# A change to a kernel

A Trainium2 kernel in raw Bass. Each change is traced through the code before it is run; then its result is given, and at the end why.

## The inputs

From the reference program:

~~~python
kernel_name = 'mk_metaformer_d1_conv_nchw128_r2_2fcd9e'
~~~

The reference program's inputs, by name, type and shape:

~~~text
x: float32 [4, 64, 32, 32]
L0_conv_offset_w: float32 [18, 64, 3, 3]
L0_conv_offset_b: float32 [18]
L0_conv_mask_w: float32 [9, 64, 3, 3]
L0_conv_mask_b: float32 [9]
L0_conv_weight: float32 [64, 64, 3, 3]
L0_conv_bn_gamma: float32 [64]
L0_conv_bn_beta: float32 [64]
L0_conv_bn_mean: float32 [64]
L0_conv_bn_var: float32 [64]
L0_ffn_sigma: float32 [16]
L0_ffn_phi: float32 [2048, 16]
L0_ffn_M_u: float32 [4, 3, 64, 64]
L0_ffn_M_phi_plus: float32 [4, 16, 64, 64]
L0_ffn_M_phi_minus: float32 [4, 16, 64, 64]
L0_ffn_log_weights: float32 [4]
L0_ffn_gumbel: float32 [4]
~~~

## The kernel

This version passes the check below. Parts that the changes do not touch are left out, as marked.

~~~python
import numpy as np
import concourse.bass as bass
from concourse import mybir
from contextlib import ExitStack
F32, F16, I32 = mybir.dt.float32, mybir.dt.float16, mybir.dt.int32
ALU, ACT, AX = mybir.AluOpType, mybir.ActivationFunctionType, mybir.AxisListType
P = 128
B, C, H, W = 4, 64, 32, 32
T = H * W
BP = B // 2
NJ = T // (2 * P)
NQ = BP * NJ
NR = 2 * NQ
BLK = 4
TAPS = 9
NOFF = 3 * TAPS
NCH = 32
ROW = 4 * C
SIDE = H + 1
PH, PW = H + 2, W + 2
K = 16
HALF = T // 2
BRANCHES = 4
HLEN = HALF + 2
HPAD = P + 2
HROW = HPAD + HALF + 2
START = 2
LN1_EPS, LN2_EPS, BN_EPS = 1e-6, 1e-5, 1e-5
U_SCALE = 32.0
PHI_SCALE = 256.0
NSLOT = 4
SEGS = [(0, HALF // 8), (HALF // 8, HALF // 4), (HALF // 4, HALF // 2), (HALF // 2, HALF)]
RSQRT_SEED = float(0x5F3759DF)
TAP_HALVES = (range(0, 5), range(5, 9))
NCOL = P + 1
WARM_UP = 6
PASSES = [(n, tuple(range(n % NJ + 1))) for n in range(NQ - 1)] + [(NQ - 1, tuple(range(NJ - 1))), (NQ - 1, (NJ - 1,))]
def metaformer_kernel(nc, x, offset_w, offset_b, mask_w, mask_b, weight, gamma, beta, mean, var,
                      sigma, phi, m_u, m_plus, m_minus, log_weights, gumbel, ident_in, grid_in, first_row_in, out):
    ctx = ExitStack()
    with ctx:
        def sb(name, shape, dt=F32):
            return ctx.enter_context(nc.sbuf_tensor(name, shape, dt))
        def sem(name):
            return ctx.enter_context(nc.semaphore(name))
        def dram(name, shape, dt=F32):
            return nc.dram_tensor(name, shape, dt, kind="Internal").ap()
        def ap(a, offset, dims):
            return bass.AP(a.tensor, offset, dims)
        padded = dram("padded", [B, PH, PW, C])
        table = [dram(f"corner_table{i}", [2 * SIDE * SIDE, ROW]) for i in range(BP)]
# ... lines 52 to 54 left out
        ident, swap = ident_swap[:, 0, :], ident_swap[:, 1, :]
# ... lines 56 to 59 left out
        ones = sb("ones", [K, P])
# ... lines 61 to 64 left out
        w_raw = sb("w_raw", [C, C * TAPS])
        w_scaled = sb("w_scaled", [C, TAPS * C])
        w_main = sb("w_main", [P, 5, C])
        bn_col = sb("bn_col", [C, 2])
        bn_row = sb("bn_row", [P, 4, C])
        x_both = sb("x_both", [P, 2 * BP * T])
        x_ch = x_both[:, 0:BP * T].rearrange("c (b t) -> c b t", b=BP)
# ... lines 72 to 88 left out
        G = sb("G", [P, BLK, TAPS, ROW])
        V = sb("V", [P, 2, TAPS * C])
# ... lines 91 to 96 left out
        st2 = sb("st2", [P, 6, 2])
# ... lines 98 to 102 left out
        phi_sb = sb("phi_sb", [P, NJ, 2, K])
        f_max = sb("f_max", [K, 4])
        f_rows = sb("f_rows", [K, 2, 2, HROW], F16)
        f_diag = sb("f_diag", [K, K])
        sig = sb("sig", [P, 4, K])
        f_scale = sb("f_scale", [P, K])
# ... lines 109 to 119 left out
        bank = [ctx.enter_context(nc.psum_tensor(f"bank{i}", [P, 512], F32)) for i in range(8)]
        conv_ps, acc_ps = bank[0:2], bank[2:4]
        val_ps, tail_ps, off_ps = bank[4:6], bank[6], bank[7]
        y_ps = tail_ps[:, 256:256 + 2 * C]
        s_x = [sem(f"s_x{i}") for i in range(BP)]
        s_ident, s_const, s_woff, s_w, s_bn, s_phi, s_mats, s_small = (
            sem(n) for n in ("s_ident", "s_const", "s_woff", "s_w", "s_bn", "s_phi", "s_mats", "s_small"))
# ... lines 127 to 131 left out
        woff_ready, woff_turned, woff_copied = sem("woff_ready"), sem("woff_turned"), sem("woff_copied")
        w_ready, w_turned, w_copied = sem("w_ready"), sem("w_turned"), sem("w_copied")
        phi_turned, f_rows_ready, f_rows_stored = sem("phi_turned"), sem("f_rows_ready"), sem("f_rows_stored")
        diag_ready, f_scale_ready, f_scale_done = sem("diag_ready"), sem("f_scale_ready"), sem("f_scale_done")
# ... lines 136 to 154 left out
        N_SMALL = 3
        block = ctx.enter_context(nc.Block())
        @block.sync
        def _(sp):
            sp.dma_start(ident_swap[:], ident_in).then_inc(s_ident, 16)
            for bp in range(BP):
                sp.dma_start(x_ch[:, bp, :], ap(x, bp * 2 * C * T, [[T, P], [1, T]])).then_inc(s_x[bp], 16)
            sp.dma_start(w_off_raw[0:2 * TAPS, :], ap(offset_w, 0, [[C * TAPS, 2 * TAPS], [1, C * TAPS]])).then_inc(s_woff, 16)
            sp.dma_start(w_off_raw[2 * TAPS:NOFF, :], ap(mask_w, 0, [[C * TAPS, TAPS], [1, C * TAPS]])).then_inc(s_woff, 16)
# ... lines 164 to 166 left out
            sp.dma_start(off_bias[:, 2 * TAPS:NOFF], ap(mask_b, 0, [[0, P], [1, TAPS]])).then_inc(s_const, 16)
            sp.dma_start(sig[:, 0, :], ap(sigma, 0, [[0, P], [1, K]])).then_inc(s_small, 16)
            sp.dma_start(br[:, 0, :], ap(log_weights, 0, [[0, P], [1, BRANCHES]])).then_inc(s_small, 16)
            sp.dma_start(br[:, 1, :], ap(gumbel, 0, [[0, P], [1, BRANCHES]])).then_inc(s_small, 16)
# ... lines 171 to 176 left out
            for col in (0, PW - 1):
                sp.dma_start(ap(padded, edge + col * C, [[PH * edge, B], [edge, H], [1, C]]),
                             zeros[:, 0:C]).then_inc(border_stored, 16)
            sp.dma_start(phi_sb[:], ap(phi, 0, [[2 * K, P], [2 * P * K, NJ], [1, 2 * K]])).then_inc(s_phi, 16)
            sp.wait_ge(border_stored, 16 * (2 * B + 2))
            def store_table(bp):
                sp.wait_ge(n_ready, bp + 1)
                for j in range(NJ):
                    for b2 in range(2):
                        b = 2 * bp + b2
                        dst = ap(padded, ((b * PH + 1 + H - 8 * (j + 1)) * PW + 1) * C, [[edge, 8], [2 * C, 16], [1, 2 * C]])
                        sp.dma_start(dst, n_store[:, 4 * bp + j, b2, :, :]).then_inc(padded_stored[bp], 16)
                sp.wait_ge(padded_stored[bp], 16 * 2 * NJ)
                for b2 in range(2):
                    for cy in range(2):
# ... lines 192 to 194 left out
            def load_matrices():
                for i, m in enumerate((m_plus, m_minus)):
                    for kh in range(2):
                        for r in range(BRANCHES):
                            sp.dma_start(m_raw[C * kh:C * kh + C, r, i, :, :],
                                          ap(m, (r * K + 8 * kh) * C * C, [[C, C], [C * C, 8], [1, C]])).then_inc(s_mats, 16)
                for half in range(2):
                    for r in range(BRANCHES):
                        sp.dma_start(mu_raw[C * half:C * half + C, r, :],
                                      ap(m_u, r * 3 * C * C, [[C, C], [C * C, 3], [1, C]])).then_inc(s_mats, 16)
# ... lines 205 to 218 left out
            for m, (n, j2s) in enumerate(PASSES):
                ncol = 2 + P * (n % NJ - j2s[0] + 1)
                seg0, nseg = unit_ranges(n % NJ)
                with sp.Fori(0, 2) as i:
                    for kk in range(8):
                        slot = kk % NSLOT
                        sp.wait_ge(filt_used[slot], START + 4 * m + 2 * i + kk // NSLOT)
                        k = 8 * i + kk
                        sp.dma_start(ring_h[:, slot].rearrange("s p h c -> s (p h) c")[:, :, 0:ncol],
                                     ap(hankel, k * 4 * HROW + HPAD - 2 - (P - 1), [[1, P], [HROW, 4], [1, ncol]])
                                     ).then_inc(filt_loaded[slot], 16)
                        sp.dma_start(ring_m[:, slot, 0:(3 * nseg - 1) * C],
                                     ap(mix_d, k * C * 12 * C + seg0 * 3 * C, [[C, 2], [12 * C, C], [1, (3 * nseg - 1) * C]])
                                     ).then_inc(filt_loaded[slot], 16)
        @block.gpsimd
        def _(pool):
            pool.memset(zeros[:], 0.0).then_inc(zeroed, 1)
            pool.memset(n_pad[:], 0.0)
            pool.memset(w_off[:], 0.0).then_inc(zeroed, 1)
            pool.memset(uT[:, :, :, 0:1], 0.0).then_inc(zeroed, 1)
            for bp in range(BP):
                pool.wait_ge(table_stored[bp], 16 * 4)
                with pool.Fori(0, NJ // 2) as i:
                    for h in range(2):
                        q = 4 * bp + 2 * i + h
                        pool.wait_ge(idx_ready, q + 1)
                        for k in range(BLK):
                            pool.wait_ge(v_ready[k % 2], START + 2 * q + k // 2 - 1)
                            pool.sem_inc(pool_marks, 1)
                            for tap in range(TAPS):
                                pool.indirect_dma_start(
                                    G[:, k, tap, :], None, table[bp],
                                    bass.IndirectOffsetOnAxis(ap=idx[:, h, k, tap:tap + 1], axis=0)
                                ).then_inc(gathered[k], 16)
        @block.vector
        def _(dve):
            steps = [0]
            def chain(ins):
                steps[0] += 1
                ins.then_inc(dve_step, 1)
                dve.wait_ge(dve_step, steps[0])
            def rsqrt(y, v, t):
                link(dve.tensor_scalar(t.bitcast(I32), v.bitcast(I32), 1, None, ALU.logical_shift_right))
                link(dve.tensor_scalar(y.bitcast(I32), t.bitcast(I32), -1.0, RSQRT_SEED, ALU.mult, ALU.add))
                for _ in range(3):
                    link(dve.scalar_tensor_tensor(t, y, -0.5, y, ALU.mult, ALU.mult))
                    link(dve.tensor_tensor(t, t, v, ALU.mult))
                    link(dve.scalar_tensor_tensor(y, t, 1.5, y, ALU.add, ALU.mult))
# ... lines 267 to 272 left out
            for bp in range(BP):
                dve.wait_ge(s_x[bp], 16)
                dve.tensor_copy(x_rev[:, bp, :], x_ch[:, bp, ::-1]).then_inc(x_reversed, 1)
            dve.wait_ge(s_woff, 32)
            raw = w_off_raw[:].rearrange("o (c t) -> o t c", t=TAPS)
# ... lines 278 to 281 left out
            for bp in range(BP):
# ... lines 283 to 297 left out
                last.then_inc(n_ready, 1)
            def offsets(bp):
                dve.wait_ge(off_turned, bp + 1)
                for b2 in range(2):
                    dst = offs[:, 4 * bp:4 * bp + 4, b2::2, :].rearrange("s (g j) p n -> s g (j p) n", g=2)
                    src = off_ps[:, 256 * b2:256 * b2 + 256].rearrange("s (m g n) -> s g m n", m=4, g=2)
                    last = dve.tensor_tensor(dst, grid[:].rearrange("s (g m) n -> s g m n", g=2), src[:, :, :, 0:NOFF], ALU.subtract)
                last.then_inc(off_copied, 1)
            def masks(bp):
                m = mask[:, 4 * bp:4 * bp + 4].rearrange("s q k t -> s (q k t)")
                dve.wait_ge(mask_exp, bp + 1)
                link(dve.tensor_scalar(m, m, 1.0, None, ALU.add))
                link(dve.reciprocal(m, m))
            def positions(q, slot):
                o = offs[:, q] if isinstance(q, int) else offs[:, bass.ds(q, 1)].rearrange("s o k n -> s (o k) n")
                mk = mask[:, q] if isinstance(q, int) else mask[:, bass.ds(q, 1)].rearrange("s o k n -> s (o k) n")
                pk = pos[:].rearrange("s k t a -> s k (t a)")
                link(dve.tensor_scalar(pk, o[:, :, 0:2 * TAPS], 0.0, float(H + 1), ALU.max, ALU.min))
                link(dve.tensor_copy(pos_i[:], pos[:]))
                link(dve.tensor_tensor(corner[:], pos_i[:], pos[:], ALU.is_gt))
                link(dve.tensor_tensor(corner[:], pos_i[:], corner[:], ALU.subtract))
                link(dve.tensor_scalar(corner[:], corner[:], float(H), None, ALU.min))
                dve.tensor_tensor(frac[:], pos[:], corner[:], ALU.subtract)
                link(dve.scalar_tensor_tensor(idx_f[:], corner[:, :, :, 0], float(SIDE), corner[:, :, :, 1], ALU.mult, ALU.add))
                dve.tensor_tensor(idx[:, slot], idx_f[:], first_row[:].unsqueeze(2).broadcast_to([P, BLK, TAPS]), ALU.add
                                  ).then_inc(idx_ready, 1)
                link(dve.tensor_scalar(anti[:], frac[:], -1.0, 1.0, ALU.mult, ALU.add))
                dve.tensor_tensor(my[:, 0], mk, anti[:, :, :, 0], ALU.mult)
                link(dve.tensor_tensor(my[:, 1], mk, frac[:, :, :, 0], ALU.mult))
                for cy in range(2):
                    dve.tensor_tensor(wts[:, slot, :, :, 2 * cy], my[:, cy], anti[:, :, :, 1], ALU.mult)
                    last = dve.tensor_tensor(wts[:, slot, :, :, 2 * cy + 1], my[:, cy], frac[:, :, :, 1], ALU.mult)
                link(last)
            dve.wait_ge(s_small, 16 * N_SMALL)
            link(dve.tensor_tensor(br[:, 2, :], br[:, 0, :], br[:, 1, :], ALU.add))
            link(dve.tensor_reduce(br[:, 3, 0:1], br[:, 2, :], AX.X, ALU.max))
            dve.tensor_scalar(br[:, 4, :], br[:, 2, :], br[:, 3, 0:1], None, ALU.subtract).then_inc(br_ready, 1)
            for r in range(BRANCHES):
                dve.memset(br[:, 8, r:r + 1], float(BRANCHES - r))
            rsqrt(sig[:, 1, :], sig[:, 0, :], sig[:, 2, :])
            link(dve.tensor_tensor(sig[:, 1, :], sig[:, 1, :], sig[:, 0, :], ALU.mult))
            offsets(0)
            masks(0)
            positions(0, 0)
            dve.wait_ge(s_w, 16)
            dve.wait_ge(s_bn, 16 * 6)
            bn = bn_row[C:C + 1]
            tmp = expo[C:C + 1]
            link(dve.tensor_scalar(bn_col[:, 1:2], bn_col[:, 1:2], BN_EPS, None, ALU.add))
            rsqrt(st2[0:C, 0, 0:1], bn_col[:, 1:2], st2[0:C, 1, 0:1])
            link(dve.tensor_tensor(bn_col[:, 0:1], bn_col[:, 0:1], st2[0:C, 0, 0:1], ALU.mult))
            dve.tensor_scalar(w_scaled[:].rearrange("o (t c) -> o t c", t=TAPS),
                              w_raw[:].rearrange("o (c t) -> o t c", t=TAPS), bn_col[:, 0:1], None, ALU.mult
                              ).then_inc(w_ready, 1)
            link(dve.tensor_scalar(bn[:, 3, :], bn[:, 3, :], BN_EPS, None, ALU.add))
            rsqrt(tmp[:, 0, :], bn[:, 3, :], tmp[:, 1, :])
            link(dve.tensor_tensor(bn[:, 0, :], bn[:, 0, :], tmp[:, 0, :], ALU.mult))
            link(dve.tensor_tensor(bn[:, 2, :], bn[:, 2, :], bn[:, 0, :], ALU.mult))
            dve.tensor_tensor(w_main[C:C + 1, 4, :], bn[:, 1, :], bn[:, 2, :], ALU.subtract).then_inc(w_ready, 1)
            dve.wait_ge(br_exp, 1)
            link(dve.reciprocal(br[:, 3, 2:3], br[:, 3, 1:2]))
            link(dve.tensor_scalar(br[:, 6, :], br[:, 5, :], br[:, 3, 2:3], None, ALU.mult))
            link(dve.tensor_reduce(br[:, 3, 3:4], br[:, 6, :], AX.X, ALU.max))
            link(dve.scalar_tensor_tensor(br[:, 7, :], br[:, 6, :], br[:, 3, 3:4], br[:, 8, :], ALU.is_ge, ALU.mult))
            link(dve.tensor_reduce(br[:, 3, 0:1], br[:, 7, :], AX.X, ALU.max))
            link(dve.tensor_scalar(br[:, 7, :], br[:, 7, :], br[:, 3, 0:1], None, ALU.is_equal))
            link(dve.tensor_tensor(br[:, 7, :], br[:, 7, :], br[:, 6, :], ALU.subtract))
            link(dve.tensor_tensor(br[:, 9, :], br[:, 7, :], br[:, 6, :], ALU.add))
            for r in range(BRANCHES):
                for sign in range(2):
                    last = dve.tensor_scalar(w_diag[:, r, sign, :], ident, br[:, 9, r:r + 1], 1.0 - 2.0 * sign, ALU.mult, ALU.mult)
            last.then_inc(w_diag_ready, 1)
            dve.wait_ge(phi_turned, 1)
            for par in range(2):
                last = dve.tensor_reduce(f_max[:, 2 + par:3 + par], bank[par][0:K, :], AX.X, ALU.max, apply_absolute_value=True)
            link(last)
            link(dve.tensor_tensor(f_max[:, 0:1], f_max[:, 2:3], f_max[:, 3:4], ALU.max))
            link(dve.tensor_scalar(f_max[:, 0:1], f_max[:, 0:1], 1e-30, 1.0 / PHI_SCALE, ALU.max, ALU.mult))
            link(dve.reciprocal(f_max[:, 1:2], f_max[:, 0:1]))
            for par in range(2):
                row = f_rows[:, par, :, HPAD:HPAD + HALF]
                link(dve.tensor_scalar(row[:, 0, :], bank[par][0:K, :], f_max[:, 1:2], None, ALU.mult))
                last = dve.scalar_tensor_tensor(row[:, 1, :], bank[par][0:K, :], f_max[:, 1:2], row[:, 0, :], ALU.mult, ALU.subtract)
            last.then_inc(f_rows_ready, 1)
            link(dve.reciprocal(f_max[:, 2:3], f_max[:, 1:2]))
            dve.tensor_scalar(f_diag[:], ident[0:K, 0:K], f_max[:, 2:3], None, ALU.mult).then_inc(diag_ready, 1)
            rsqrt(sig[:, 3, :], sig[:, 1, :], sig[:, 2, :])
            link(dve.tensor_tensor(sig[:, 3, :], sig[:, 3, :], sig[:, 1, :], ALU.mult))
            dve.wait_ge(f_scale_ready, 1)
            dve.scalar_tensor_tensor(f_scale[:], bank[4][:, 0:K], 1.0 / U_SCALE, sig[:, 3, :], ALU.mult, ALU.mult
                                     ).then_inc(f_scale_done, 1)
            def weigh(q, slot, p, b2):
                k = 2 * p + b2
                dve.wait_ge(gathered[k], 16 * TAPS * (q + 1))
                g = G[:, k].rearrange("s t (n c) -> s (t n) c", c=C)
                w = wts[:, slot, k].rearrange("s t n -> s (t n)").unsqueeze(2).broadcast_to([P, 4 * TAPS, C])
                link(dve.tensor_tensor(g, g, w, ALU.mult))
                link(dve.tensor_tensor(G[:, k, :, 0:2 * C], G[:, k, :, 0:2 * C], G[:, k, :, 2 * C:4 * C], ALU.add))
                if b2 == 0:
                    dve.wait_ge(val_turned, START + 2 * q + p)
                dve.tensor_tensor(V[:, b2].rearrange("s (t c) -> s t c", c=C), G[:, k, :, 0:C], G[:, k, :, C:2 * C], ALU.add
                                  ).then_inc(v_ready[b2], 1)
            def finish(q, p):
                r = 2 * q + p
                xs = x_tok[:, bass.ds(q, 1), p].rearrange("s o b c -> s (o b) c")
                x2 = x2_tok[:, bass.ds(r, 1)].rearrange("s o b c -> s (o b) c")
                hi = u_hi[:, bass.ds(q, 1), :, p].rearrange("s o b c -> s (o b) c")
                lo = u_lo[:, bass.ds(q, 1), :, p].rearrange("s o b c -> s (o b) c")
                u = u_tok[:].rearrange("s (b c) -> s b c", b=2)
                dve.wait_ge(y_exp, r + 1)
                link(dve.tensor_scalar(expo[:], expo[:], 1.0, None, ALU.add))
                link(dve.reciprocal(sil[:], expo[:]))
                dve.tensor_tensor(sil[:], y_ps.rearrange("s (b c) -> s b c", b=2), sil[:], ALU.mult).then_inc(y_used, 1)
                dve.wait_ge(y_used, START + r + 1)
                link(dve.tensor_tensor(x2, xs, sil[:], ALU.add))
                dve.sem_inc(dve_marks, 1)
                link(dve.tensor_reduce(st2[:, 0, :], x2, AX.X, ALU.add))
                link(dve.tensor_scalar(st2[:, 1, :], st2[:, 0, :], 1.0 / C, None, ALU.mult))
                link(dve.tensor_tensor(cen[:], x2, st2[:, 1, :].unsqueeze(2).broadcast_to([P, 2, C]), ALU.subtract))
                link(dve.tensor_tensor(sq[:], cen[:], cen[:], ALU.mult))
                link(dve.tensor_reduce(st2[:, 2, :], sq[:], AX.X, ALU.add))
                link(dve.tensor_scalar(st2[:, 3, :], st2[:, 2, :], 1.0 / C, LN2_EPS, ALU.mult, ALU.add))
                rsqrt(st2[:, 4, :], st2[:, 3, :], st2[:, 5, :])
                dve.wait_ge(u_turned, START + r)
                link(dve.tensor_tensor(u, cen[:],
                                       st2[:, 4, :].unsqueeze(2).broadcast_to([P, 2, C]), ALU.mult))
                link(dve.tensor_scalar(hi, u, U_SCALE, None, ALU.mult))
                dve.scalar_tensor_tensor(lo, u, U_SCALE, hi, ALU.mult, ALU.subtract).then_inc(u_ready, 1)
            def quarter(q, slot, last=False):
                if not last:
                    positions(q + 1, 1 - slot)
                weigh(q, slot, 1, 0)
                finish(q, 0)
                weigh(q, slot, 1, 1)
                if not last:
                    weigh(q + 1, 1 - slot, 0, 0)
                finish(q, 1)
                if not last:
                    weigh(q + 1, 1 - slot, 0, 1)
            offsets(1)
            masks(1)
            weigh(0, 0, 0, 0)
            weigh(0, 0, 0, 1)
            quarter(0, 0)
            per_loop = LINKS_PER_QUARTER * 2
            with dve.Fori(0, NQ // 2 - 1) as i:
                at0 = steps[0]
                def link(ins, i=i, at0=at0):
                    steps[0] += 1
                    ins.then_inc(dve_step, 1)
                    dve.wait_ge(dve_step, steps[0] + per_loop * i)
                quarter(2 * i + 1, 1)
                quarter(2 * i + 2, 0)
                assert steps[0] - at0 == per_loop, (steps[0] - at0)
            steps[0] += per_loop * (NQ // 2 - 2)
            link = chain
            quarter(NQ - 1, 1, last=True)
        @block.scalar
        def _(act):
            act.dma_start(w_raw[:], ap(weight, 0, [[C * TAPS, C], [1, C * TAPS]])).then_inc(s_w, 16)
            for i, v in enumerate((gamma, var)):
                act.dma_start(bn_col[:, i:i + 1], ap(v, 0, [[1, C], [1, 1]])).then_inc(s_bn, 16)
            for i, v in enumerate((gamma, beta, mean, var)):
                act.dma_start(bn_row[C:C + 1, i, :], ap(v, 0, [[C, 1], [1, C]])).then_inc(s_bn, 16)
            for s in (u_copied, *conv_copied):
                act.sem_inc(s, START)
            for g in range(4):
                bp, jj = divmod(g, 2)
                act.wait_ge(x_turned, g + 1)
                act.copy(x_tok[:, 4 * bp + 2 * jj:4 * bp + 2 * jj + 2].rearrange("s q p b c -> s (q p b c)"),
                         bank[g][:]).then_inc(x_copied, 1)
            act.wait_ge(woff_turned, 1)
            act.wait_ge(zeroed, 2)
            act.copy(w_off[:, :, 0:NOFF], bank[6][:, 0:TAPS * NOFF].rearrange("c (t n) -> c t n", t=TAPS)).then_inc(woff_copied, 1)
            def lay_out_normalised(bp):
                for jj in range(2):
                    act.wait_ge(n_turned, 2 * bp + jj + 1)
                    for p in range(2):
                        last = act.copy(n_pad[:, bp, 17 - 16 * jj:33 - 16 * jj, 2 - p:2 - p + W - 1:2],
                                        bank[2 + jj][:, 256 * p:256 * p + 256].rearrange("c (y x) -> c y x", x=16))
                    last.then_inc(n_copied, 1)
            def lay_out_offsets(bp):
                act.wait_ge(off_done, bp + 1)
                if bp:
                    act.wait_ge(off_turned, bp)
                act.copy(off_ch[:, 0, :], bank[0][:])
                act.copy(off_ch[:, 1, :], bank[1][:]).then_inc(off_laid, 1)
            def exp_masks(bp):
                act.wait_ge(off_copied, bp + 1)
                qs = slice(4 * bp, 4 * bp + 4)
                act.activation(mask[:, qs].rearrange("s q k t -> s (q k) t"),
                               offs[:, qs].rearrange("s q k n -> s (q k) n")[:, :, 2 * TAPS:NOFF], ACT.Exp).then_inc(mask_exp, 1)
            lay_out_normalised(0)
            act.wait_ge(br_ready, 1)
            act.activation(br[:, 5, :], br[:, 4, :], ACT.Exp, accum_out=br[:, 3, 1:2]).then_inc(br_exp, 1)
            lay_out_offsets(0)
            exp_masks(0)
            lay_out_normalised(1)
            lay_out_offsets(1)
            act.wait_ge(w_turned, 1)
            act.copy(w_main[:, 0:4, :], bank[6][:, 0:4 * C].rearrange("k (t o) -> k t o", t=4))
            act.copy(w_main[0:C, 4, :], bank[6][0:C, 4 * C:5 * C]).then_inc(w_copied, 1)
            exp_masks(1)
            for r in range(BRANCHES):
                for par in range(2):
                    act.wait_ge(mats_summed, 3 * r + par + 1)
                    if par == 0 and r >= 2:
                        act.wait_ge(mats_stored[r % 2], 32)
                    sums = bank[par][:].rearrange("d (k e) -> d k e", k=8)
                    if par == 0:
                        act.copy(m_out[:, r % 2, :, 2, :], sums)
                    act.copy(m_out[:, r % 2, :, par, :], sums).then_inc(mats_ready, 1)
                act.wait_ge(mats_summed, 3 * r + 3)
                act.copy(mu[:, 3 - r].rearrange("d i e -> d (i e)"), bank[2][:, 0:3 * C]).then_inc(mu_ready, 1)
            def copy_values(r):
                act.wait_ge(val_turned, START + r + 1)
                for b2 in range(2):
                    act.copy(vT[:, b2, 0:4, :], val_ps[b2][:].rearrange("k (m s) -> k m s", m=4))
                act.copy(vT[0:C, :, 4, :], tail_ps[0:C, 0:256].rearrange("k (b s) -> k b s", b=2)).then_inc(val_copied, 1)
            def exp_y(r):
                act.wait_ge(y_done, r + 1)
                act.wait_ge(y_used, START + r)
                act.activation(expo[:], y_ps.rearrange("s (b c) -> s b c", b=2), ACT.Exp, scale=-1.0).then_inc(y_exp, 1)
            def copy_tokens(q, i):
                act.wait_ge(u_turned, START + 2 * q + i + 1)
                act.copy(uT[:, bass.ds(i, 1), q // NJ, 1 + P * (q % NJ):1 + P * (q % NJ) + P].rearrange("c o a -> c (o a)"),
                         val_ps[0][:, 0:P]).then_inc(u_copied, 1)
            copy_values(0)
            exp_y(0)
            copy_tokens(0, 0)
            copy_values(1)
            exp_y(1)
            copy_tokens(0, 1)
            act.wait_ge(f_scale_done, 1)
            def copy_products(m, kk, i):
                for b2 in range(2):
                    act.wait_ge(conv_done[b2], 16 * m + 8 * i + kk + 1)
                    act.sem_inc(act_marks, 1)
                    for src in range(2):
                        half = slice(C * src, C * src + C)
                        c = conv_ps[b2][half, :]
                        first, stride = ((1, NCOL), (NCOL, 1 - NCOL))[src]
                        c = bass.AP(c.tensor, c.offset + first, [c.ap[0], [stride, 2], [1, P]])
                        last = act.activation(u_conv[half, kk % 2, b2], c, ACT.Copy, scale=f_scale[half, bass.ds(8 * i + kk, 1)])
                    last.then_inc(conv_copied[b2], 1)
            for m, (n, j2s) in enumerate(PASSES):
                def half_pass(i):
                    r = hosted(m, i)
                    for kk in range(8):
                        copy_products(m, kk, i)
                        if r is not None and kk == VALUES_AT:
                            copy_values(r)
                        if r is not None and kk == Y_AT:
                            exp_y(r)
                        if r is not None and kk == TOKENS_AT:
                            copy_tokens(n + 1 if m < NQ - 2 else NQ - 1, r % 2 if isinstance(r, int) else i)
                run_halves(act, m, half_pass)
                if j2s[-1] == n % NJ:
                    act.wait_ge(filt_used[NSLOT - 1], START + 4 * (m + 1))
                    if n >= 2:
                        act.wait_ge(out_stored[n % 2], 16 * (n // 2))
                    act.copy(o_sb[:, n % 2, :].rearrange("e (a p) -> e p a", p=2),
                             acc_ps[n % 2][:, 0:2 * P].rearrange("e (p a) -> e p a", p=2)).then_inc(out_copied, 1)
                    act.wait_ge(out_copied, n + 1)
                    act.dma_start(ap(out, (n // NJ) * 2 * C * T + 2 * P * (n % NJ), [[T, P], [1, 2 * P]]),
                                  o_sb[:, n % 2, :]).then_inc(out_stored[n % 2], 16)
            for stored in out_stored:
                act.wait_ge(stored, 16 * NQ // 2)
        @block.tensor
        def _(pe):
# ... lines 568 to 570 left out
            for g in range(4):
# ... lines 572 to 574 left out
                for j2 in range(2):
                    for p in range(2):
                        t = T - 255 - 256 * (2 * jj + j2) - p
                        last = pe.transpose(bank[g][:, P * (2 * j2 + p):P * (2 * j2 + p) + P], x_rev[:, bp, t:t + 255:2], ident)
                last.then_inc(x_turned, 1)
            pe.wait_ge(woff_ready, 1)
            for t in range(TAPS):
                last = pe.transpose(bank[6][:, NOFF * t:NOFF * t + NOFF], w_off_dup[:, t].rearrange("o h c -> o (h c)"),
                                    ident[0:NOFF, 0:NOFF])
            last.then_inc(woff_turned, 1)
            def keep_warm(n):
                for _ in range(n):
                    pe.matmul(val_ps[0][:], ident, x_ch[:, 0, 0:512], start=True, stop=True)
            def turn_normalised(bp):
                pe.wait_ge(n_ready, bp + 1)
                pe.wait_ge(x_copied, 4)
                for jj in range(2):
                    for j2 in range(2):
                        for p in range(2):
                            last = pe.transpose(bank[2 + jj][:, 256 * p + P * (1 - j2):256 * p + P * (1 - j2) + P],
                                                n_tok[:, 4 * bp + 2 * jj + j2, p].rearrange("s b c -> s (b c)"), ident)
                    last.then_inc(n_turned, 1)
            def convolve_offsets(bp):
                pe.wait_ge(n_copied, 2 * (bp + 1))
                if bp:
                    pe.wait_ge(off_laid, bp)
                pe.wait_ge(woff_copied, 1)
                for t in range(len(TAP_HALVES[0])):
                    for b2 in range(2):
                        for tg in range(2):
                            if t == len(TAP_HALVES[tg]):
                                continue
                            tap = TAP_HALVES[tg][t]
                            dy, dx = divmod(tap, 3)
                            for jj in range(2):
                                half = slice(C * b2, C * b2 + C)
                                y0, x0 = 18 - 16 * jj - dy, 2 - dx
                                a = n_pad[half, bp, y0:y0 + 16, x0:x0 + W - 1:2]
                                a = bass.AP(a.tensor, a.offset, [a.ap[0], [1, 2], *a.ap[1:]])
                                group = NCH * (2 * tg + jj)
                                last = pe.matmul(bank[b2][group:group + NCH, :], w_off[half, tap, :], a,
                                                 start=(t == 0), stop=(tap == TAP_HALVES[tg][-1]))
                last.then_inc(off_done, 1)
            def turn_offsets(bp):
                pe.wait_ge(off_laid, bp + 1)
                if bp:
                    pe.wait_ge(off_copied, bp)
                for b2 in range(2):
                    for j2 in range(2):
                        for p in range(2):
                            col = 64 * (4 * b2 + 2 * j2 + p)
                            src = 256 * (1 - p) + P * (1 - j2)
                            last = pe.matmul(off_ps[:, col:col + 64], off_ch[:, b2, src:src + P], fold, start=True, stop=True)
                last.then_inc(off_turned, 1)
            keep_warm(WARM_UP)
            turn_normalised(0)
            keep_warm(2)
            convolve_offsets(0)
            turn_offsets(0)
            turn_normalised(1)
            keep_warm(2)
            convolve_offsets(1)
            turn_offsets(1)
            pe.wait_ge(w_ready, 2)
            for m in range(5):
                rows = min(P, (TAPS - 2 * m) * C)
                last = pe.transpose(bank[6][0:rows, C * m:C * m + C], w_scaled[:, P * m:P * m + rows], ident[0:C, 0:C])
            last.then_inc(w_turned, 1)
            pe.wait_ge(off_laid, 2)
            pe.wait_ge(s_phi, 16)
            for par in range(2):
                for j in range(NJ):
                    last = pe.transpose(bank[par][0:K, P * j:P * j + P], phi_sb[:, j, par, :], ident)
            last.then_inc(phi_turned, 1)
            pe.wait_ge(diag_ready, 1)
            pe.matmul(val_ps[0][:, 0:K], ones[:], f_diag[:], start=True, stop=True).then_inc(f_scale_ready, 1)
            pe.wait_ge(w_diag_ready, 1)
            pe.wait_ge(s_mats, 16 * 6 * BRANCHES)
            for r in range(BRANCHES):
                for par in range(2):
                    if r:
                        pe.wait_ge(mats_ready, 2 * r - 1 + par)
                    pe.matmul(bank[par][:], w_diag[:, r, 0, :], m_raw[:, r, 0].rearrange("d k e -> d (k e)"),
                              start=(r == 0), stop=False, skip_group_check=True)
                    pe.matmul(bank[par][:], w_diag[:, r, par, :], m_raw[:, r, 1].rearrange("d k e -> d (k e)"),
                              start=False, stop=(r == BRANCHES - 1), skip_group_check=True).then_inc(mats_summed, 1)
                if r:
                    pe.wait_ge(mu_ready, r)
                pe.matmul(bank[2][:, 0:3 * C], w_diag[:, r, 0, :], mu_raw[:, r, :], start=(r == 0),
                          stop=(r == BRANCHES - 1), skip_group_check=True).then_inc(mats_summed, 1)
            def turn_values(r):
                for b2 in range(2):
                    pe.wait_ge(v_ready[b2], START + r + 1)
                pe.wait_ge(y_used, START + r)
                pe.wait_ge(u_copied, START + r)
                for b2 in range(2):
                    for m in range(4):
                        pe.transpose(val_ps[b2][:, P * m:P * m + P], V[:, b2, P * m:P * m + P], ident)
                    last = pe.transpose(tail_ps[0:C, P * b2:P * b2 + P], V[:, b2, 4 * P:4 * P + C], ident)
                last.then_inc(val_turned, 1)
            def convolve_values(r):
                pe.wait_ge(val_copied, r + 1)
                for b2 in range(2):
                    for m in range(5):
                        rows = min(P, (TAPS - 2 * m) * C + 1)
                        last = pe.matmul(y_ps[:, C * b2:C * b2 + C], vT[0:rows, b2, m, :], w_main[0:rows, m, :],
                                         start=(m == 0), stop=(m == 4))
                last.then_inc(y_done, 1)
            def turn_tokens(r):
                pe.wait_ge(u_ready, r + 1)
                pe.matmul(val_ps[0][:, 0:P], u_tok[:], swap, start=True, stop=True).then_inc(u_turned, 1)
            pe.wait_ge(w_copied, 1)
            pe.wait_ge(f_scale_done, 1)
            pe.wait_ge(zeroed, 3)
            turn_values(0)
            convolve_values(0)
            turn_tokens(0)
            turn_values(1)
            convolve_values(1)
            turn_tokens(1)
            for m, (n, j2s) in enumerate(PASSES):
                bp, j = divmod(n, NJ)
                seg0, nseg = unit_ranges(j)
                acc = acc_ps[n % 2]
                opens, closes = j2s[0] == 0, j2s[-1] == j
                ranges = [(s, max(SEGS[s][0], P * j) - P * j, min(SEGS[s][1], P * j + P) - P * j)
                          for s in range(seg0, seg0 + nseg)]
                def convolve(kk, i):
                    slot = kk % NSLOT
                    pe.wait_ge(filt_loaded[slot], 32 * (4 * m + 2 * i + kk // NSLOT + 1))
                    for b2 in range(2):
                        pe.wait_ge(conv_copied[b2], START + 16 * m + 8 * i + kk)
                        for j2 in j2s:
                            c0 = 1 + P * (j - j2)
                            for e, (u, part) in enumerate(((u_hi, 0), (u_hi, 1), (u_lo, 0))):
                                h = ring_h[:, slot, :, part, c0:c0 + NCOL]
                                last = pe.matmul(conv_ps[b2][:, 0:2 * NCOL].rearrange("c (t a) -> c t a", t=2),
                                                 u[:, NJ * bp + j2, b2].rearrange("s p c -> s (p c)"), h,
                                                 start=(j2 == j2s[0] and e == 0), stop=(j2 == j2s[-1] and e == 2))
                        last.then_inc(conv_done[b2], 1)
                def mix(kk, i):
# ... lines 716 to 720 left out
                    for s, a0, a1 in ranges:
                        for p in range(2):
                            for b2 in range(2):
                                first = ((s - seg0) * 3 + p) * C
                                last = pe.matmul(acc[C * b2:C * b2 + C, P * p + a0:P * p + a1], ring_m[:, slot, first:first + C],
                                                 u_conv[:, kk % 2, b2, p, a0:a1], start=start and p == 0, stop=False,
                                                 skip_group_check=True)
                    last.then_inc(filt_used[slot], 1)
                if opens and n >= 2:
                    pe.wait_ge(out_copied, n - 1)
# ... lines 731 to 744 left out
                def half_pass(i):
                    r = hosted(m, i)
                    for kk in range(8):
                        convolve(kk, i)
                        if kk:
                            mix(kk - 1, i)
                        if r is not None and kk == VALUES_AT:
                            turn_values(r)
                        if r is not None and kk == Y_AT:
                            convolve_values(r)
                        if r is not None and kk == TOKENS_AT:
                            turn_tokens(r)
                    mix(7, i)
                run_halves(pe, m, half_pass)
LINKS_PER_QUARTER = 61
VALUES_AT, Y_AT, TOKENS_AT = 1, 3, 7
def hosted(m, i):
    if m < NQ - 2:
        return 2 * m + 2 + i
    return {(NQ - 2, 1): NR - 2, (NQ - 1, 0): NR - 1}.get((m, i))
def run_halves(engine, m, body):
    if m < NQ - 2:
        with engine.Fori(0, 2) as i:
            body(i)
    else:
        for i in range(2):
            body(i)
def unit_ranges(j):
    hit = [s for s, (a, b) in enumerate(SEGS) if a < P * (j + 1) and b > P * j]
    return hit[0], len(hit)
_INS = ['x', 'L0_conv_offset_w', 'L0_conv_offset_b', 'L0_conv_mask_w', 'L0_conv_mask_b', 'L0_conv_weight',
        'L0_conv_bn_gamma', 'L0_conv_bn_beta', 'L0_conv_bn_mean', 'L0_conv_bn_var', 'L0_ffn_sigma', 'L0_ffn_phi',
        'L0_ffn_M_u', 'L0_ffn_M_phi_plus', 'L0_ffn_M_phi_minus', 'L0_ffn_log_weights', 'L0_ffn_gumbel']
def constants():
    s = P - 1 - np.arange(P)
    grid = np.zeros((P, 2 * NJ, NOFF), np.float32)
    for j in range(NJ):
        for p in range(2):
            for t in range(TAPS):
                grid[:, 2 * j + p, 2 * t] = H + 1 - (8 * j + s // 16 + t // 3)
                grid[:, 2 * j + p, 2 * t + 1] = W + 1 - (2 * (s % 16) + p + t % 3)
    first = np.array([k % 2 * SIDE * SIDE for k in range(BLK)], np.float32)
    return {"ident": np.stack([np.eye(P), np.eye(P)[::-1], np.tile(np.eye(C), (2, 2))], 1).astype(np.float32), "grid": grid, "first_row": np.tile(first, (P, 1))}
def kernel(**inputs):
# ... lines 789 to 794 left out
    for name, a in [(n, inputs[n]) for n in _INS] + list(constants().items()):
        a = _np.ascontiguousarray(a)
        arrays[f"in_{name}_dram"] = a
        args.append(nc.dram_tensor(f"in_{name}_dram", a.shape, _mybir.dt.from_np(a.dtype), kind="ExternalInput").ap())
    args.append(nc.dram_tensor("out_0_dram", (B, C, H, W), _mybir.dt.float32, kind="ExternalOutput").ap())
# ... lines 800 to 803 left out
~~~

## The check

Each version is built for the chip and then run in the instruction-level simulator with its race detector on. The run must end, and the outputs must be finite and agree with the reference within bounds. A version can fail by a data race, a semaphore race, a deadlock, NaN or inf, wrong values, a read of memory that it has not written, or a refusal by the build. The simulator fills memory that was never written with NaN and refuses most reads of bytes that still belong to an earlier tile. The race detector takes semaphore waits and drains, with what follows from them, as order. Queue order serves between TensorE's matmuls and transposes, except in the row-tile case below; on another engine it does not order a compute instruction's write after an earlier compute instruction's read, whatever the distance. It also counts as data races, when nothing orders them, two engines on one PSUM bank and 32-partition quadrant, reads included; two matmuls from different row tiles of one tiling mode into one bank and quadrant; and two Pool instructions in which different Q7 cores both read or both write the same 16 partitions, the cores being counted from each operand's start partition. A wait on an engine's compute instruction covers its earlier compute instructions. Most reads of SBUF or PSUM bytes last written under another tensor's name are refused, padding included.

## Change 1, to the kernel above

~~~diff
--- before.py
+++ after.py
@@ -33,8 +33,8 @@
 RSQRT_SEED = float(0x5F3759DF)
 TAP_HALVES = (range(0, 5), range(5, 9))
 NCOL = P + 1
-WARM_UP = 6
-PASSES = [(n, tuple(range(n % NJ + 1))) for n in range(NQ - 1)] + [(NQ - 1, tuple(range(NJ - 1))), (NQ - 1, (NJ - 1,))]
+WARM_UP, WARM_UP_UNITS = 9, 5
+PASSES = [(n, tuple(range(n % NJ + 1))) for n in range(NQ)]
 def metaformer_kernel(nc, x, offset_w, offset_b, mask_w, mask_b, weight, gamma, beta, mean, var,
                       sigma, phi, m_u, m_plus, m_minus, log_weights, gumbel, ident_in, grid_in, first_row_in, out):
     ctx = ExitStack()
@@ -336,24 +336,19 @@
                 dve.memset(br[:, 8, r:r + 1], float(BRANCHES - r))
             rsqrt(sig[:, 1, :], sig[:, 0, :], sig[:, 2, :])
             link(dve.tensor_tensor(sig[:, 1, :], sig[:, 1, :], sig[:, 0, :], ALU.mult))
-            offsets(0)
-            masks(0)
-            positions(0, 0)
-            dve.wait_ge(s_w, 16)
+            rsqrt(sig[:, 3, :], sig[:, 1, :], sig[:, 2, :])
+            link(dve.tensor_tensor(sig[:, 3, :], sig[:, 3, :], sig[:, 1, :], ALU.mult))
             dve.wait_ge(s_bn, 16 * 6)
             bn = bn_row[C:C + 1]
             tmp = expo[C:C + 1]
-            link(dve.tensor_scalar(bn_col[:, 1:2], bn_col[:, 1:2], BN_EPS, None, ALU.add))
-            rsqrt(st2[0:C, 0, 0:1], bn_col[:, 1:2], st2[0:C, 1, 0:1])
-            link(dve.tensor_tensor(bn_col[:, 0:1], bn_col[:, 0:1], st2[0:C, 0, 0:1], ALU.mult))
-            dve.tensor_scalar(w_scaled[:].rearrange("o (t c) -> o t c", t=TAPS),
-                              w_raw[:].rearrange("o (c t) -> o t c", t=TAPS), bn_col[:, 0:1], None, ALU.mult
-                              ).then_inc(w_ready, 1)
             link(dve.tensor_scalar(bn[:, 3, :], bn[:, 3, :], BN_EPS, None, ALU.add))
             rsqrt(tmp[:, 0, :], bn[:, 3, :], tmp[:, 1, :])
             link(dve.tensor_tensor(bn[:, 0, :], bn[:, 0, :], tmp[:, 0, :], ALU.mult))
             link(dve.tensor_tensor(bn[:, 2, :], bn[:, 2, :], bn[:, 0, :], ALU.mult))
             dve.tensor_tensor(w_main[C:C + 1, 4, :], bn[:, 1, :], bn[:, 2, :], ALU.subtract).then_inc(w_ready, 1)
+            offsets(0)
+            masks(0)
+            positions(0, 0)
             dve.wait_ge(br_exp, 1)
             link(dve.reciprocal(br[:, 3, 2:3], br[:, 3, 1:2]))
             link(dve.tensor_scalar(br[:, 6, :], br[:, 5, :], br[:, 3, 2:3], None, ALU.mult))
@@ -367,25 +362,28 @@
                 for sign in range(2):
                     last = dve.tensor_scalar(w_diag[:, r, sign, :], ident, br[:, 9, r:r + 1], 1.0 - 2.0 * sign, ALU.mult, ALU.mult)
             last.then_inc(w_diag_ready, 1)
+            dve.wait_ge(s_w, 16)
+            dve.wait_ge(s_bn, 16 * 6)
+            link(dve.tensor_scalar(bn_col[:, 1:2], bn_col[:, 1:2], BN_EPS, None, ALU.add))
+            rsqrt(st2[0:C, 0, 0:1], bn_col[:, 1:2], st2[0:C, 1, 0:1])
+            link(dve.tensor_tensor(bn_col[:, 0:1], bn_col[:, 0:1], st2[0:C, 0, 0:1], ALU.mult))
+            dve.tensor_scalar(w_scaled[:].rearrange("o (t c) -> o t c", t=TAPS),
+                              w_raw[:].rearrange("o (c t) -> o t c", t=TAPS), bn_col[:, 0:1], None, ALU.mult
+                              ).then_inc(w_ready, 1)
             dve.wait_ge(phi_turned, 1)
             for par in range(2):
-                last = dve.tensor_reduce(f_max[:, 2 + par:3 + par], bank[par][0:K, :], AX.X, ALU.max, apply_absolute_value=True)
+                last = dve.tensor_reduce(f_max[:, 2 + par:3 + par], val_ps[par][0:K, :], AX.X, ALU.max, apply_absolute_value=True)
             link(last)
             link(dve.tensor_tensor(f_max[:, 0:1], f_max[:, 2:3], f_max[:, 3:4], ALU.max))
             link(dve.tensor_scalar(f_max[:, 0:1], f_max[:, 0:1], 1e-30, 1.0 / PHI_SCALE, ALU.max, ALU.mult))
             link(dve.reciprocal(f_max[:, 1:2], f_max[:, 0:1]))
             for par in range(2):
                 row = f_rows[:, par, :, HPAD:HPAD + HALF]
-                link(dve.tensor_scalar(row[:, 0, :], bank[par][0:K, :], f_max[:, 1:2], None, ALU.mult))
-                last = dve.scalar_tensor_tensor(row[:, 1, :], bank[par][0:K, :], f_max[:, 1:2], row[:, 0, :], ALU.mult, ALU.subtract)
+                link(dve.tensor_scalar(row[:, 0, :], val_ps[par][0:K, :], f_max[:, 1:2], None, ALU.mult))
+                last = dve.scalar_tensor_tensor(row[:, 1, :], val_ps[par][0:K, :], f_max[:, 1:2], row[:, 0, :], ALU.mult, ALU.subtract)
             last.then_inc(f_rows_ready, 1)
             link(dve.reciprocal(f_max[:, 2:3], f_max[:, 1:2]))
             dve.tensor_scalar(f_diag[:], ident[0:K, 0:K], f_max[:, 2:3], None, ALU.mult).then_inc(diag_ready, 1)
-            rsqrt(sig[:, 3, :], sig[:, 1, :], sig[:, 2, :])
-            link(dve.tensor_tensor(sig[:, 3, :], sig[:, 3, :], sig[:, 1, :], ALU.mult))
-            dve.wait_ge(f_scale_ready, 1)
-            dve.scalar_tensor_tensor(f_scale[:], bank[4][:, 0:K], 1.0 / U_SCALE, sig[:, 3, :], ALU.mult, ALU.mult
-                                     ).then_inc(f_scale_done, 1)
             def weigh(q, slot, p, b2):
                 k = 2 * p + b2
                 dve.wait_ge(gathered[k], 16 * TAPS * (q + 1))
@@ -423,22 +421,28 @@
                                        st2[:, 4, :].unsqueeze(2).broadcast_to([P, 2, C]), ALU.mult))
                 link(dve.tensor_scalar(hi, u, U_SCALE, None, ALU.mult))
                 dve.scalar_tensor_tensor(lo, u, U_SCALE, hi, ALU.mult, ALU.subtract).then_inc(u_ready, 1)
-            def quarter(q, slot, last=False):
-                if not last:
-                    positions(q + 1, 1 - slot)
+            def quarter(q, slot):
+                positions(q + 1, 1 - slot)
                 weigh(q, slot, 1, 0)
                 finish(q, 0)
                 weigh(q, slot, 1, 1)
-                if not last:
-                    weigh(q + 1, 1 - slot, 0, 0)
+                weigh(q + 1, 1 - slot, 0, 0)
                 finish(q, 1)
-                if not last:
-                    weigh(q + 1, 1 - slot, 0, 1)
+                weigh(q + 1, 1 - slot, 0, 1)
+            weigh(0, 0, 0, 0)
+            weigh(0, 0, 0, 1)
+            dve.wait_ge(f_scale_ready, 1)
+            dve.scalar_tensor_tensor(f_scale[:], bank[3][:, 0:K], 1.0 / U_SCALE, sig[:, 3, :], ALU.mult, ALU.mult
+                                     ).then_inc(f_scale_done, 1)
+            positions(1, 1)
+            weigh(0, 0, 1, 0)
+            finish(0, 0)
+            weigh(0, 0, 1, 1)
             offsets(1)
             masks(1)
-            weigh(0, 0, 0, 0)
-            weigh(0, 0, 0, 1)
-            quarter(0, 0)
+            finish(0, 1)
+            weigh(1, 1, 0, 0)
+            weigh(1, 1, 0, 1)
             per_loop = LINKS_PER_QUARTER * 2
             with dve.Fori(0, NQ // 2 - 1) as i:
                 at0 = steps[0]
@@ -451,7 +455,10 @@
                 assert steps[0] - at0 == per_loop, (steps[0] - at0)
             steps[0] += per_loop * (NQ // 2 - 2)
             link = chain
-            quarter(NQ - 1, 1, last=True)
+            weigh(NQ - 1, 1, 1, 0)
+            finish(NQ - 1, 0)
+            weigh(NQ - 1, 1, 1, 1)
+            finish(NQ - 1, 1)
         @block.scalar
         def _(act):
             act.dma_start(w_raw[:], ap(weight, 0, [[C * TAPS, C], [1, C * TAPS]])).then_inc(s_w, 16)
@@ -550,7 +557,7 @@
                         if r is not None and kk == Y_AT:
                             exp_y(r)
                         if r is not None and kk == TOKENS_AT:
-                            copy_tokens(n + 1 if m < NQ - 2 else NQ - 1, r % 2 if isinstance(r, int) else i)
+                            copy_tokens(n + 1, i)
                 run_halves(act, m, half_pass)
                 if j2s[-1] == n % NJ:
                     act.wait_ge(filt_used[NSLOT - 1], START + 4 * (m + 1))
@@ -584,7 +591,7 @@
             last.then_inc(woff_turned, 1)
             def keep_warm(n):
                 for _ in range(n):
-                    pe.matmul(val_ps[0][:], ident, x_ch[:, 0, 0:512], start=True, stop=True)
+                    pe.matmul(bank[6][:], ident, x_ch[:, 0, 0:512], start=True, stop=True)
             def turn_normalised(bp):
                 pe.wait_ge(n_ready, bp + 1)
                 pe.wait_ge(x_copied, 4)
@@ -626,13 +633,19 @@
                             src = 256 * (1 - p) + P * (1 - j2)
                             last = pe.matmul(off_ps[:, col:col + 64], off_ch[:, b2, src:src + P], fold, start=True, stop=True)
                 last.then_inc(off_turned, 1)
+            pe.wait_ge(woff_copied, 1)
             keep_warm(WARM_UP)
             turn_normalised(0)
-            keep_warm(2)
+            keep_warm(1)
             convolve_offsets(0)
             turn_offsets(0)
             turn_normalised(1)
-            keep_warm(2)
+            pe.wait_ge(s_phi, 16)
+            for par in range(2):
+                for j in range(NJ):
+                    last = pe.transpose(val_ps[par][0:K, P * j:P * j + P], phi_sb[:, j, par, :], ident)
+            last.then_inc(phi_turned, 1)
+            keep_warm(1)
             convolve_offsets(1)
             turn_offsets(1)
             pe.wait_ge(w_ready, 2)
@@ -641,13 +654,6 @@
                 last = pe.transpose(bank[6][0:rows, C * m:C * m + C], w_scaled[:, P * m:P * m + rows], ident[0:C, 0:C])
             last.then_inc(w_turned, 1)
             pe.wait_ge(off_laid, 2)
-            pe.wait_ge(s_phi, 16)
-            for par in range(2):
-                for j in range(NJ):
-                    last = pe.transpose(bank[par][0:K, P * j:P * j + P], phi_sb[:, j, par, :], ident)
-            last.then_inc(phi_turned, 1)
-            pe.wait_ge(diag_ready, 1)
-            pe.matmul(val_ps[0][:, 0:K], ones[:], f_diag[:], start=True, stop=True).then_inc(f_scale_ready, 1)
             pe.wait_ge(w_diag_ready, 1)
             pe.wait_ge(s_mats, 16 * 6 * BRANCHES)
             for r in range(BRANCHES):
@@ -662,6 +668,8 @@
                     pe.wait_ge(mu_ready, r)
                 pe.matmul(bank[2][:, 0:3 * C], w_diag[:, r, 0, :], mu_raw[:, r, :], start=(r == 0),
                           stop=(r == BRANCHES - 1), skip_group_check=True).then_inc(mats_summed, 1)
+            pe.wait_ge(diag_ready, 1)
+            pe.matmul(bank[3][:, 0:K], ones[:], f_diag[:], start=True, stop=True).then_inc(f_scale_ready, 1)
             def turn_values(r):
                 for b2 in range(2):
                     pe.wait_ge(v_ready[b2], START + r + 1)
@@ -684,13 +692,14 @@
                 pe.wait_ge(u_ready, r + 1)
                 pe.matmul(val_ps[0][:, 0:P], u_tok[:], swap, start=True, stop=True).then_inc(u_turned, 1)
             pe.wait_ge(w_copied, 1)
-            pe.wait_ge(f_scale_done, 1)
             pe.wait_ge(zeroed, 3)
             turn_values(0)
             convolve_values(0)
             turn_tokens(0)
             turn_values(1)
             convolve_values(1)
+            for _ in range(WARM_UP_UNITS):
+                pe.matmul(bank[1][:], ident, x_both[:, 3072:3584], start=True, stop=True)
             turn_tokens(1)
             for m, (n, j2s) in enumerate(PASSES):
                 bp, j = divmod(n, NJ)
@@ -759,11 +768,9 @@
 LINKS_PER_QUARTER = 61
 VALUES_AT, Y_AT, TOKENS_AT = 1, 3, 7
 def hosted(m, i):
-    if m < NQ - 2:
-        return 2 * m + 2 + i
-    return {(NQ - 2, 1): NR - 2, (NQ - 1, 0): NR - 1}.get((m, i))
+    return 2 * m + 2 + i if m < NQ - 1 else None
 def run_halves(engine, m, body):
-    if m < NQ - 2:
+    if m < NQ:
         with engine.Fori(0, 2) as i:
             body(i)
     else:
~~~

### Trace

1. The hunks, in diff order.
- Constants: `WARM_UP` 6→9, new `WARM_UP_UNITS = 5`, and `PASSES` becomes NQ = 8 entries instead of 9.
- DVE prologue: the `sig[:, 3]` rsqrt moves early. The `bn` row work moves ahead of `offsets(0)`, and `w_scaled` moves after `w_diag`.
- DVE phi: reads go from `bank[par]` (banks 0, 1) to `val_ps[par]` (banks 4, 5). The `f_scale` step is removed here.
- DVE quarters: `quarter` loses `last`. Quarter 0 is written out, `f_scale` reads `bank[3]`, and `offsets(1)`/`masks(1)` move between `weigh(0, 0, 1, 1)` and `finish(0, 1)`.
- DVE tail: quarter 7 is written out.
- ACT: only the arguments of `copy_tokens` in the passes change.
- PE: `keep_warm` writes `bank[6]`, with a new wait on `woff_copied`. The phi transposes move earlier into banks 4/5. The `f_scale` matmul moves after the matrix sums into `bank[3]`. The `f_scale_done` wait is dropped. Five warm-up matmuls go into `bank[1]` from `x_both[:, 3072:3584]`.
- `hosted` and `run_halves` now always use `Fori`.

2. Passes. With NJ = 4 and NQ = 8, m equals n. `hosted(0, i)` gives 2+i, `hosted(3, i)` gives 8+i, `hosted(6, i)` gives 14+i, and `hosted(7, i)` gives None. All r from 2 to 15 are hosted once, and r = 0, 1 run before the passes. `copy_tokens(n + 1, i)` at m = 6 uses q = 7 and waits for `u_turned` ≥ 2+14+i+1, which matches r = 14+i. Filter counts use `4 * m + 2 * i`; SP, PE and ACT all iterate the same `PASSES`. This closes for the printed lines. `mix` is partly left out and is not judged.

3. DVE loop. Three trips run quarters (1,2), (3,4), (5,6). The last calls `positions(7, 1)`, `weigh(7, 1, 0, 0)` and `weigh(7, 1, 0, 1)`. The tail then does the p = 1 weighs and both finishes of q = 7. That is the same work as the former `last=True` call. The body of `quarter` in the loop has the same link count, so the 122 assertion holds.

4. The `w_ready` order. Does PE's `pe.wait_ge(w_ready, 2)` still cover both writers? The `w_main` row increments it first and `w_scaled` second, both on DVE. The value 2 needs both, so the transposes read finished `w_scaled`. Closed.

5. Phi in banks 4/5. PE writes `val_ps[par]` after `s_phi`, and DVE waits for `phi_turned` ≥ 1. The next PE write to bank 4 is `turn_values(0)`, behind `v_ready[0]` ≥ START+1, a DVE increment later than the phi reads. `keep_warm` no longer touches bank 4. The DVE wait for `phi_turned` needs PE to pass `turn_normalised(1)`, which does not depend on later DVE work. Closed.

6. `bank[6]` warm-ups. ACT reads bank 6 for `w_off` and increments `woff_copied`; PE now waits for it before `keep_warm`. Later transposes into bank 6 are on the same engine. Closed.

7. `bank[3]` for `f_scale`. ACT's last earlier read is in `lay_out_normalised(1)`, covered by `n_copied` ≥ 4 in `convolve_offsets(1)`. DVE reads after `f_scale_ready`. The next PE use of bank 3 is `acc_ps[1]` in pass 1, after `turn_tokens(0)`'s wait for `u_ready`, which DVE raises later than the read. Closed.

8. Where does `offsets(1)` now sit, and who waits for it? Only `offsets` increments the semaphore: `last.then_inc(off_copied, 1)`. `offsets(0)` gives 1 and `offsets(1)` gives 2. ACT's order is printed and unchanged: `lay_out_offsets(1)`, `act.wait_ge(w_turned, 1)`, the two `w_main` copies, `exp_masks(1)`, then the loop over `mats_summed`. `exp_masks(1)` starts with `act.wait_ge(off_copied, bp + 1)`, that is ≥ 2. So ACT issues no `mats_ready` before DVE runs `offsets(1)`.

9. What must DVE pass to reach `offsets(1)`? In order: `weigh(0, 0, 0, 0)`, `weigh(0, 0, 0, 1)`, `dve.wait_ge(f_scale_ready, 1)`, `positions(1, 1)`, `weigh(0, 0, 1, 0)`, `finish(0, 0)`, `weigh(0, 0, 1, 1)`. The first suspect is `f_scale_ready`. Its one increment is PE's matmul into `bank[3]`, now placed after the whole matrix loop.

10. PE's matrix loop by hand. For r = 0 there is no wait on ACT: `mats_summed` reaches 3. For r = 1, par = 0: `pe.wait_ge(mats_ready, 2 * r - 1 + par)` is ≥ 1. `mats_ready` comes from ACT's `act.copy(m_out[:, r % 2, :, par, :], sums).then_inc(mats_ready, 1)`, which sits after `exp_masks(1)`. With ACT held at `off_copied` ≥ 2 (value 1), `mats_ready` stays 0 and PE stops there.

11. The cycle: DVE waits for `f_scale_ready` (0, needs 1) from PE. PE waits for `mats_ready` (0, needs 1) from ACT. ACT waits for `off_copied` (1, needs 2) from DVE, whose `offsets(1)` is behind its own wait. Each engine's stream runs its waits in program order, so nothing slips past. Could the old order have avoided this? Yes: `f_scale_ready` came before PE's matrix loop, and `offsets(1)` followed it without any need for `mats_ready`.

12. Does a second link hold even without `f_scale_ready`? `finish(0, 0)` waits for `y_exp` ≥ 1, and `exp_y(0)` on ACT comes after `exp_masks(1)` and the matrix copies. That is a second closed cycle over the same wait.

13. Do the ACT lines move anywhere unseen? The ACT hunk offset is +7 both at the end of the DVE tail and at the `copy_tokens` hunk, and the preceding ACT lines are printed whole. `exp_masks(1)` is unmoved.

14. Remaining place: the warm-up reads `x_both[:, 3072:3584]`. Columns past 2048 are outside `x_ch`, and the lines that name them are left out, so their writer cannot be settled. The instruction follows `convolve_values(1)` on PE, which is never reached. Likewise `bank[1]` would be free after `val_copied` ≥ 2, since ACT's matrix copies precede it.

15. Weighing. The printed accesses before the stall (steps 4 to 7) are ordered. The three-engine cycle of step 11 depends on no timing and occurs on every schedule, before any output is stored. The `x_both` question lies beyond it. The forecast is a run that stops with DVE, PE and ACT waiting on each other.

Verdict before the run: it deadlocks (chance of passing: 2 in 100).

### Result

The version deadlocked.

~~~text
DeadlockException: Deadlock detected!
simulate(): machine quiescent with 61 timeline(s) still parked — deadlock:
  core 0 I-132: parked on SemWait { wait: SyncWait { sync_type: semaphore, id: 136, ant_name: Some("mats_ready"), wait_mode: sem_ge_imm, wait_value: Some(2), wait_reg: None }, receive_overhead_ns: 0 }
  core 0 I-2521: parked on SemWait { wait: SyncWait { sync_type: semaphore, id: 132, ant_name: Some("f_scale_ready"), wait_mode: sem_ge_imm, wait_value: Some(1), wait_reg: None }, receive_overhead_ns: 7 }
  core 0 I-3536: parked on SemWait { wait: SyncWait { sync_type: semaphore, id: 143, ant_name: Some("off_copied"), wait_mode: sem_ge_imm, wait_value: Some(2), wait_reg: None }, receive_overhead_ns: 8 }
[cut]
~~~

## Trying a fix

Steps 8 to 12 found this fault: f_scale_ready at 1 is DVE's wait and off_copied at 2 is ACT's. The printed mats_ready wait at 2 is not PE's first one, which needs 1; likely SP's, in left-out lines, and the list is cut. ACT's exp_masks(1) must follow DVE's new offsets(1) position.

~~~diff
--- before.py
+++ after.py
@@ -505,5 +505,4 @@
             act.copy(w_main[:, 0:4, :], bank[6][:, 0:4 * C].rearrange("k (t o) -> k t o", t=4))
             act.copy(w_main[0:C, 4, :], bank[6][0:C, 4 * C:5 * C]).then_inc(w_copied, 1)
-            exp_masks(1)
             for r in range(BRANCHES):
                 for par in range(2):
@@ -533,4 +532,5 @@
             exp_y(0)
             copy_tokens(0, 0)
+            exp_masks(1)
             copy_values(1)
             exp_y(1)
~~~

The matrix copies, copy_values(0), exp_y(0) and copy_tokens(0, 0) no longer need offsets(1), so f_scale_ready and y_exp reach 1. DVE then runs offsets(1), ACT's exp_masks(1) releases masks(1), and finish(0, 1) precedes copy_tokens(0, 1). No semaphore count changes, and bank 7 stays untouched meanwhile. The main risk is a hidden fault in x_both[:, 3072:3584], whose alias is left out but is likely x_rev, or in the left-out pass lines. Chance of passing: 82 in 100.

The patched version passed the check.

The pass confirms that the cycle is gone. The patch cures it and keeps the change; its two hunks were tested only together, and the patched version was not run on a chip. ACT's `copy_values(1)` now comes after the wait for `offsets(1)`, an order it does not need. Just before `copy_tokens(0, 1)` would also do. That SP owns the `mats_ready` wait and that `x_rev` owns the columns remain guesses at left-out lines.

## Why change 1 failed

The deciding rule comes from the code: each engine's waits run in program order, so an increment cannot come before a wait that stands ahead of it. Before the change, `f_scale_ready` came before the matrix loop, and `offsets(1)` came before any `weigh` or `finish`. A chip would hang too, since the Trainium skill's page on debugging hangs lists unsatisfiable semaphore waits as a cause.

The trace in hindsight. The forecast of a deadlock was right; steps 8 to 11 decided it.

Step 1 has one false phrase: "`hosted` and `run_halves` now always use `Fori`". Only `run_halves` opens a `Fori`; `hosted` returns `2 * m + 2 + i` or None.

Step 12's second cycle is real by the code. No run isolates it, and the repair removes it as well.

Step 14 left the writer of `x_both[:, 3072:3584]` open because lines are left out. The patched version keeps that read and passes, so the check accepts it, but the writer is still not shown.

To carry over. When a change moves a producer or a consumer behind another cross-engine wait, list every wait that the other engines pass in program order before the matching increment. Include unchanged lines such as `exp_masks(1)`, and look for a cycle.
